# A change to a kernel

A Trainium2 kernel in raw Bass. Each change is traced through the code before it is run; then its result is given, and at the end why.

## The inputs

The reference program's inputs, by name, type and shape:

~~~text
x: float32 [8, 256, 144]
cond_1152: float32 [8, 144]
L0_cond_W_qkv: float32 [144, 432]
L0_cond_b_qkv: float32 [432]
L0_cond_W_proj: float32 [144, 144]
L0_cond_b_proj: float32 [144]
L0_cond_W_fc1: float32 [144, 576]
L0_cond_b_fc1: float32 [576]
L0_cond_W_fc2: float32 [576, 144]
L0_cond_b_fc2: float32 [144]
L0_cond_W_ada: float32 [144, 864]
L0_cond_b_ada: float32 [864]
L1_cond_P: float32 [144, 64]
L1_cond_W: float32 [2016, 144]
L1_cond_b: float32 [2016]
~~~

## The kernel

This version passes the check below. Parts that the changes do not touch are left out, as marked.

~~~python
from contextlib import ExitStack
import concourse.bass as bass
from concourse import mybir
F32 = mybir.dt.float32
BF16 = mybir.dt.bfloat16
ACT = mybir.ActivationFunctionType
ALU = mybir.AluOpType
AX = mybir.AxisListType
def cond_seq_program(nc, x, cond, w_qkv, b_qkv, w_proj, b_proj, w_fc1, b_fc1, w_fc2, b_fc2,
                     w_ada, b_ada, p_mat, w_rot, b_rot, out):
    B, L, C = x.shape
    H = 16
    D = C // H
    FF = w_fc1.shape[1]
    R = p_mat.shape[1]
    NV = w_rot.shape[0]
    LT = L // 128
    NT = B * LT
    CB = C - 128
    QC = 96
# ... lines 21 to 26 stand in the diff
    SQUARINGS = 14
    VR = 16
    VP = NV // VR
# ... lines 30 to 32 left out
    with ctx:
        def sb(name, shape, dt=F32):
            return ctx.enter_context(nc.sbuf_tensor(name, shape, dt))
# ... lines 36 to 41 left out
        ident = sb("ident", [128, 128])
        identb = sb("identb", [128, 128], BF16)
        half_i = sb("half_i", [R, B, R])
        ones_row = sb("ones_row", [1, 128])
# ... lines 46 to 52 stand in the diff
        wfc1_b = sb("wfc1_b", [CB + 1, FF])
        wfc2 = sb("wfc2", [97, FC, C])
        wada_a = sb("wada_a", [128, 6 * C])
        wada_b = sb("wada_b", [CB + 1, 6 * C])
        pa = sb("pa", [128, R])
        pbm = sb("pbm", [CB, R])
# ... lines 59 to 65 stand in the diff
        crec = sb("crec", [B, C])
        silu = sb("silu", [B, C + 1])
# ... lines 68 to 71 left out
        ms = sb("ms", [128, 2, 2 * C])
        vsb = wr[0:B, :, :].rearrange("b r k -> b (r k)")[:, 0:NV]
        up = sb("up", [R, B, R])
        aa = sb("aa", [R, B, 2, R])
# ... lines 76 to 81 stand in the diff
        gm = sb("gm", [R, 2 * R + 1])
        ew = sb("ew", [R, R])
        rp = sb("rp", [1, 1])
        linv = sb("linv", [R, R])
        linvT = sb("linvT", [R, R])
        pT = sb("pT", [R, C])
        qtu = sb("qtu", [R, C])
        qsq = sb("qsq", [R, C])
        qn = sb("qn", [R, 8])
# ... lines 91 to 100 stand in the diff
        mv = sb("mv", [128, NT, 2])
# ... lines 102 to 105 left out
        lnu = sb("lnu", [128, NT])
# ... lines 107 to 115 stand in the diff
        qs = sb("qs", [128, 2, H, L], BF16)
        ks = sb("ks", [128, 2, H, L], BF16)
        ve = sb("ve", [128, 2, LT, H, 32])
# ... lines 119 to 123 left out
        rden = sb("rden", [128, LT, H])
        otok = sb("otok", [128, LT, C + 1])
        oTa = sb("oTa", [128, L])
# ... lines 127 to 137 stand in the diff
        m7 = pb("m7", [128, 512])
        misc = {6: m6, 7: m7}
        S = {}
        def s(name):
            if name not in S:
                S[name] = sem(name)
            return S[name]
        A_STAGES = {"P": -1, "X": 0, "M": 1, "F": 2, "N": 3}
        A_USES = {6: [("qk01", "F"), ("tt0", "P"), ("qk2", "F"), ("oc", "P"), ("hT", "N"), ("nmT", "M")],
                  7: [("tt1", "P"), ("v", "M"), ("proj", "P"), ("oT0", "X"), ("oT1", "X"), ("oT2", "X"), ("oT3", "X")]}
        A_FIRST, A_LAST = -3, B
        B_STAGES = {"R": -1, "D": 0, "U": 1, "N": 2}
        B_USES = {6: [("x2T", "R"), ("hT", "N"), ("w", "R")], 7: [("fc2", "D"), ("z", "R")]}
        B_FIRST, B_LAST = -2, B
# ... lines 152 to 164 left out
            def filled(self, ins, name):
                ins.then_inc(s(f"bank{self.where[name][0]}_filled"), 1)
# ... lines 167 to 174 left out
            def drained(self, ins, name):
                ins.then_inc(s(f"bank{self.where[name][0]}_drained"), 1)
            def await_drain(self, eng, name, b):
                bank, k = self.at(name, b)
                eng.wait_ge(s(f"bank{bank}_drained"), k + 1)
        def settled(eng, name):
            eng.sem_inc(s(f"{name}_passed"), 1)
        UA = Shared(A_STAGES, A_USES, A_FIRST, {6: 0, 7: 0})
        UB = Shared(B_STAGES, B_USES, B_FIRST, {bank: (A_LAST - A_FIRST + 1) * len(names) for bank, names in A_USES.items()})
        def real(b):
            return not isinstance(b, int) or 0 <= b < B
        def later(b):
            return not isinstance(b, int) or b > 0
        def run(eng, first, last, lo, hi, turn):
            for t in range(first, lo):
                turn(t, t % 2)
            with eng.Fori(0, (hi - lo) // 2) as i:
                for u in range(2):
                    turn(i * 2 + (lo + u), (lo + u) % 2)
            for t in range(hi, last + 1):
                turn(t, t % 2)
        A_TURNS = (A_FIRST, A_LAST, 1, 5)
# ... lines 197 to 199 left out
        def _(sp):
# ... lines 201 to 216 left out
            sp.dma_start(wp_b[0:CB, :], w_proj[128:C, :]).then_inc(s("wp_loaded"), 16)
            sp.dma_start(wp_b[CB:CB + 1, :], b_proj.rearrange("(a n) -> a n", a=1)).then_inc(s("wp_loaded"), 16)
            sp.dma_start(wfc1_a[:, :], w_fc1[0:128, :]).then_inc(s("mlp_loaded"), 16)
            sp.dma_start(wfc1_b[0:CB, :], w_fc1[128:C, :]).then_inc(s("mlp_loaded"), 16)
# ... lines 221 to 226 stand in the diff
            for i, at in enumerate((2, 5)):
                sp.dma_start(gates[:, i, :, :], scr_ada[:, at * C:at * C + C].partition_broadcast(128)).then_inc(s("gates_loaded"), 16)
            sp.wait_ge(s("v_ready"), 4)
            sp.wait_ge(s("up_zeroed"), 1)
            at = 0
            for i in range(R - 1):
                n = R - 1 - i
                sp.dma_start(up[i:i + 1, :, i + 1:R], vsb[:, at:at + n], allow_slow_non_contiguous=(n == 1)).then_inc(s("up_loaded"), 16)
                at += n
            def modulation(b, slot, at, n):
                if later(n):
# ... lines 238 to 244 stand in the diff
            def turn_a(t, par):
                if real(t + 3):
                    modulation(t + 3, (par + 1) % 2, 0, t + 3)
                if real(t + 2):
                    b = t + 2
                    UA.await_drain(sp, "qk2", b)
                    settled(sp, "sp")
                    if later(b):
                        sp.wait_ge(s("stacks_loaded"), b * 96)
                        settled(sp, "sp")
                    sp.dma_start(scr_qk[0].rearrange("(c p) n -> p c n", p=QC), parts[:, 0, :, :]).then_inc(s("parts_written"), 16)
                    for i, name in enumerate(("mid_ready", "low_ready")):
                        sp.wait_ge(s(name), b + 1)
                        settled(sp, "sp")
                        sp.dma_start(scr_qk[i + 1].rearrange("(c p) n -> p c n", p=QC), parts[:, i + 1, :, :]).then_inc(s("parts_written"), 16)
                    sp.wait_ge(s("parts_written"), b * 48 + 48)
                    settled(sp, "sp")
                    if real(t):
                        sp.wait_ge(s("exp_done"), t * 8 + 10)
                        settled(sp, "sp")
                    qkv = scr_qk.rearrange("t (k d h) n -> t k d (h n)", k=2, d=D)
                    for stack, which, runs in ((qs, 0, Q_RUNS), (ks, 1, K_RUNS)):
                        row = 0
                        for part, n, repeat in runs:
                            src = qkv[part:part + n, which]
                            if repeat > 1:
                                src = src.to_broadcast([repeat, D, H * L])
                            rows = D * n * repeat
                            sp.dma_start(stack[row:row + rows, par, :, :].rearrange("p h l -> p (h l)"), src).then_inc(s("stacks_loaded"), 16)
                            row += rows
                if real(t + 1):
                    b = t + 1
                    UA.await_drain(sp, "nmT", b)
                    settled(sp, "sp")
                    sp.dma_start(qs[KS:KS + 2, (par + 1) % 2, :, :].rearrange("t h l -> t (h l)"), nmT[:, :]).then_inc(s("shift_loaded"), 16)
# ... lines 280 to 292 left out
        def _(pool):
            def zero_then_select(t, view, pattern, base, fill, name):
                nc.gpsimd.memset(t, 0.0).then_inc(s(name), 1)
                pool.wait_ge(s(name), 1)
                nc.gpsimd.affine_select(out=view, in_=view, compare_op=ALU.not_equal, fill=fill, base=base,
                                        pattern=pattern, channel_multiplier=1).then_inc(s(name), 1)
# ... lines 299 to 302 left out
            zero_then_select(gm[:, :], gm[:, R + 1:2 * R + 1], [[-1, R]], 0, 1.0, "gm_ready")
# ... lines 304 to 313 stand in the diff
            pool.wait_ge(s("stacks_zeroed"), 2)
# ... lines 315 to 317 left out
            pool.wait_ge(s("ve_zeroed"), 1)
# ... lines 319 to 361 stand in the diff
            act.sem_inc(s("exp_done"), 2)
# ... lines 363 to 365 left out
            nc.scalar.copy(siluT_a[:, :], ps[0][:, 0:B]).then_inc(s("siluT_ready"), 1)
# ... lines 367 to 372 left out
            for i in range(4):
                act.wait_ge(s("v_filled"), i + 1)
# ... lines 375 to 380 stand in the diff
                m = u.await_fill(act, "hT", b)
                if u is UA and (not isinstance(b, int) or b >= 2):
                    UA.await_drain(act, "v", b - 2)
# ... lines 384 to 390 stand in the diff
                    m = UA.await_fill(act, "qk01", b)
                    if later(b):
                        act.wait_ge(s("rest_ready"), b)
                        act.wait_ge(s("parts_written"), b * 48)
                    both = m[0:QC, :].rearrange("p (c l) -> p c l", c=2)
                    nc.scalar.copy(qk32[:, 0:2, :], both)
                    UA.drained(nc.scalar.copy(parts[:, 0, 0:2, :], both), "qk01")
                    m = UA.await_fill(act, "qk2", b)
                    nc.scalar.copy(qk32[:, 2, :], m[0:QC, 0:L])
                    UA.drained(nc.scalar.copy(parts[:, 0, 2, :], m[0:QC, 0:L]), "qk2")
                if real(t - 1):
                    m = UA.await_fill(act, "oc", t - 1)
                    nc.scalar.copy(oTa[:, :], m[:, 0:L])
                    UA.drained(nc.scalar.copy(oTb[:, :], m[0:CB + 1, L:2 * L]), "oc")
                def exps(g):
                    for mt in range(LT):
                        n = 2 * g + mt
                        act.wait_ge(s("scores_filled"), t * 8 + n + 1)
                        if mt == 0 and g >= 2:
                            UA.await_drain(act, f"oT{g - 2}", t)
                        nc.scalar.activation(pex[:, n % 4, :, :], pst[n % 2][:, :, :], ACT.Exp,
                                             scale=ATT_SCALE).then_inc(s("exp_done"), 1)
                def evac_oT(g):
                    m = UA.await_fill(act, f"oT{g}", t)
                    if g == 0 and later(t):
                        UA.await_drain(act, "tt1", t - 1)
                    UA.drained(nc.scalar.copy(oT[:, g, :], m[:, 0:L]), f"oT{g}")
                if real(t):
                    exps(0)
                    exps(1)
                    evac_oT(0)
                    exps(2)
                if real(t + 3):
                    evac_hT(UA, t + 3, (par + 1) % 2)
                if real(t):
                    evac_oT(1)
                    exps(3)
                    evac_oT(2)
                    evac_oT(3)
# ... lines 430 to 452 left out
        def _(dve):
            steps = [0]
            def then(ins, name="dve_step"):
                steps[0] += 1
                ins.then_inc(s("dve_step"), 1)
# ... lines 458 to 467 stand in the diff
            nc.vector.tensor_tensor(silu[:, 0:C], csb[:, :], crec[:, :], ALU.mult).then_inc(s("silu_ready"), 1)
# ... lines 469 to 478 left out
            def statistics(n):
# ... lines 480 to 489 left out
                then(nc.vector.tensor_tensor(lnu[:, :], lnt[:, :], lnv[:, :], ALU.mult))
                then(nc.vector.tensor_scalar(lnt[:, :], lnu[:, :], -0.5, 1.5, ALU.mult, ALU.add))
# ... lines 492 to 510 stand in the diff
            then(nc.vector.tensor_copy(qtu[:, :], pst[0][0:R, 0, 0:C]))
            then(nc.vector.tensor_tensor(qsq[:, :], qtu[:, :], qtu[:, :], ALU.mult))
            nc.vector.tensor_reduce(qn[:, 0:1], qsq[:, :], AX.X, ALU.add).then_inc(s("qn_ready"), 1)
# ... lines 514 to 518 left out
            then(nc.vector.tensor_tensor(qn[:, 6:7], qn[:, 5:6], qn[:, 2:3], ALU.mult))
            nc.vector.tensor_scalar(qt[:, :], qtu[:, :], qn[:, 6:7], None, ALU.mult).then_inc(s("qt_ready"), 1)
# ... lines 521 to 546 stand in the diff
            for i in range(2):
                nc.vector.tensor_scalar(aa[:, :, i, :], q0[:, :, :], (-1.0) ** i * 2.0 ** -SQUARINGS, None, ALU.mult).then_inc(s("aa_ready"), 1)
# ... lines 549 to 565 left out
            with dve.Fori(0, SQUARINGS) as j:
                for i in range(2):
                    dve.wait_ge(s("sq_filled"), j * 2 + i + 1)
                    e = ef[:, hB * i:hB * i + hB, :, :].rearrange("p b e n -> p (b e n)")
# ... lines 570 to 581 stand in the diff
                for t in range(LT):
                    i = b * LT + t
                    ins = nc.vector.tensor_scalar(hb[:, t, :], xin[:, bass.ds(i, 1), :].rearrange("p a c -> p (a c)"),
# ... lines 585 to 590 left out
            def turn_a(t, par):
# ... lines 592 to 599 left out
                def maxima(us):
                    for u in us:
                        k, lt = u // 2, u % 2
# ... lines 603 to 608 stand in the diff
                    if real(t - 1):
                        UA.await_drain(dve, "oT3", t - 1)
                    slot = (par + 1) % 2
                    UA.drained(nc.vector.tensor_copy(ve[:, slot, :, :, 0:D], m[:, 0:LT * C].rearrange("p (t h d) -> p t h d", t=LT, d=D)), "v")
                    maxima(range(4, 6))
                if real(t - 1):
# ... lines 615 to 627 stand in the diff
                    dve.wait_ge(s("max_done"), b * 16 + 18)
                    nc.vector.tensor_copy(nmb[:, :, 0, :], nm[:, :, :]).then_inc(s("shift_high"), 1)
                    dve.wait_ge(s("shift_high"), b + 1)
                    nc.vector.tensor_tensor(nmb[:, :, 1, :], nm[:, :, :], nmb[:, :, 0, :], ALU.subtract).then_inc(s("shift_ready"), 1)
                    m = UA.await_fill(dve, "nmT", b)
# ... lines 633 to 647 stand in the diff
                        dve.wait_ge(s("x2_ready"), t)
                    UB.drained(gated(m, t, 1), "fc2")
                if real(t - 1):
# ... lines 651 to 655 left out
                    slot = (par + 1) % 2
# ... lines 657 to 662 left out
        def _(pe):
# ... lines 664 to 690 left out
            for i in range(4):
                if i >= 2:
                    pe.wait_ge(s("v_ready"), i - 1)
                cols = slice(504 * i, 504 * i + 504)
# ... lines 695 to 697 left out
                mm(o, ones_row[0:1, 0:B], br[0:1, cols], start=False, stop=True).then_inc(s("v_filled"), 1)
            pe.wait_ge(s("p_loaded"), 32)
            tr(pst[1][0:R, 0, 0:128], pa[:, :], ident[:, :])
# ... lines 701 to 725 stand in the diff
            last.then_inc(s("upT_filled"), 1)
            pe.wait_ge(s("aa_ready"), 2)
            for b in range(B):
                last = mm(pst[1][0:R, b // 4, R * (b % 4):R * (b % 4) + R], aa[:, b, 1, :], aa[:, b, 0, :], start=True, stop=True)
# ... lines 730 to 734 left out
            for b in range(B):
                for e in range(2):
                    last = mm(ef_out(b, e), a2[:, b, :], qq[:, b, e, :], start=True, stop=True)
            last.then_inc(s("e0_filled"), 1)
            with pe.Fori(0, SQUARINGS) as j:
                for i in range(2):
                    pe.wait_ge(s("ef_step"), j * 2 + i + 1)
                    settled(pe, "pe")
                    for b in range(4 * i, 4 * i + 4):
# ... lines 744 to 758 stand in the diff
                    k = src.shape[2] - 128
                    last = tr(m[0:k, L + 128 * lt:L + 128 * lt + 128], src[:, lt, 128:128 + k], ident[:, :])
                return last
            def project(o, a, b, wa, wb):
# ... lines 763 to 771 stand in the diff
            pe.wait_ge(s("identb_ready"), 1)
            pe.wait_ge(s("wp_loaded"), 48)
            def turn_a(t, par):
# ... lines 775 to 779 left out
                def qk(name, chunks):
                    def make(b):
                        UA.await_drain(pe, "hT", b)
# ... lines 783 to 790 stand in the diff
                    def make(b):
                        UA.await_drain(pe, "oT3", b)
                        m = UA.claim(pe, f"tt{lt}", b)
                        for g in range(G):
                            last = tr(m[:, 128 * g:128 * g + 128], oT[:, g, 128 * lt:128 * lt + 128], ident[:, :])
                        UA.filled(last, f"tt{lt}")
                    use(f"tt{lt}", t - 1, make)
                def max_scores(us):
# ... lines 799 to 803 left out
                    for u in us:
                        k, lt = u // 2, u % 2
                        pe.wait_ge(s("max_done"), (t + 1) * 16 + u + 1)
                        for i in range(2):
                            hd = 2 * k + i
                            last = mm(ps[u % 2][:, L * i:L * i + L], qs[0:KS, slot, hd, 128 * lt:128 * lt + 128],
                                      ks[0:KS, slot, hd, :], start=True, stop=True)
                        last.then_inc(s("max_filled"), 1)
                def values(b):
                    slot = (par + 1) % 2
# ... lines 814 to 821 stand in the diff
                    m = UA.claim(pe, "oc", b)
                    UA.filled(two_chunks(m, otok), "oc")
                def projection(b):
                    UA.await_drain(pe, "oc", b)
                    m = UA.claim(pe, "proj", b)
                    for lt in range(LT):
                        rows = slice(128 * lt, 128 * lt + 128)
                        last = project(m[:, C * lt:C * lt + C], oTa[:, rows], oTb[:, rows], wp_a[:, :], wp_b[:, :])
# ... lines 830 to 884 left out
            run(pe, *A_TURNS, turn_a)
# ... lines 886 to 891 stand in the diff
                        make(b)
                    else:
                        UB.skip(pe, name, b)
                def up_projection():
                    b, slot = t + 1, (par + 1) % 2
                    if not real(b):
                        return
                    UB.await_drain(pe, "hT", b)
                    if not isinstance(b, int) or b >= 2:
                        pe.wait_ge(s("gelu_done"), b - 1)
# ... lines 902 to 908 stand in the diff
                    m = UB.claim(pe, "x2T", b)
                    UB.filled(two_chunks(m, x2c[:, (par + 1) % 2, :, :]), "x2T")
                def down_projection(b):
                    pe.wait_ge(s("gelu_done"), b + 1)
                    m = UB.claim(pe, "fc2", b)
                    for lt in range(LT):
                        for c in range(FC):
                            k = 97 if c == FC - 1 else 96
                            last = mm(m[:, C * lt:C * lt + C], gT[0:k, par, c, 128 * lt:128 * lt + 128], wfc2[0:k, c, :],
# ... lines 918 to 958 left out
~~~

## The check

Each version is built for the chip and then run in the instruction-level simulator with its race detector on. The run must end, and the outputs must be finite and agree with the reference within bounds. A version can fail by a data race, a semaphore race, a deadlock, NaN or inf, wrong values, a read of memory that it has not written, or a refusal by the build. The simulator fills memory that was never written with NaN and refuses most reads of bytes that still belong to an earlier tile.

## Change 1, to the kernel above

~~~diff
--- before.py
+++ after.py
@@ -21,6 +21,7 @@
     NQ = 2 * C // QC
     FC = FF // 96
     G = H // 4
+    SR = 6 * CB + 3
     KS = 96
     ATT_SCALE = float(D) ** -0.5
     ATT_EPS = 1e-6
@@ -46,7 +47,10 @@
         wqkv_a = sb("wqkv_a", [128, 3 * C])
         wqkv_b = sb("wqkv_b", [CB + 1, 3 * C])
         wqk_a = sb("wqk_a", [128, 2 * C])
-        wqk_b = sb("wqk_b", [CB + 1, 2 * C])
+        wqkv_r = sb("wqkv_r", [SR, 3 * C], BF16)
+        wfc1_r = sb("wfc1_r", [SR, FF], BF16)
+        wqk_r = sb("wqk_r", [SR, 2 * C], BF16)
+        wpart = sb("wpart", [CB + 1, 3, 3 * C + FF], BF16)
         wp_a = sb("wp_a", [128, C])
         wp_b = sb("wp_b", [CB + 1, C])
         wfc1_a = sb("wfc1_a", [128, FF])
@@ -59,7 +63,8 @@
         wr = sb("wr", [VP, VR, C])
         br = sb("br", [1, NV])
         wrT_a = sb("wrT_a", [128, NV])
-        wrT_b = sb("wrT_b", [CB, NV])
+        late = sb("late", [128, NV])
+        wrT_b = late[0:CB, :]
         csb = sb("csb", [B, C])
         cexp = sb("cexp", [B, C])
         cden = sb("cden", [B, C])
@@ -76,6 +81,7 @@
         a2 = sb("a2", [R, B, R])
         q0 = sb("q0", [R, B, R])
         qq = sb("qq", [R, B, 2, R])
+        wrest = qq[0:CB + 1, :, :, :].rearrange("p b t r -> p (b t r)")[:, 0:3 * C + FF]
         ef = sb("ef", [R, B, 2, R])
         efs = sb("efs", [R, B, R])
         fq = sb("fq", [R, B, C])
@@ -91,10 +97,15 @@
         qt = sb("qt", [R, C])
         qa = sb("qa", [128, R])
         qb = sb("qb", [CB, R])
-        sm = sb("sm", [R, 2, R + 1])
-        ew2 = sb("ew2", [R, 2, R])
-        sg = sb("sg", [1, R])
-        st1 = sb("st1", [1, 4])
+        q1 = sb("q1", [R, R])
+        q1m = sb("q1m", [R, R])
+        q1r = sb("q1r", [R, R])
+        q1u = sb("q1u", [R, R])
+        pm = sb("pm", [R, R])
+        sgn = sb("sgn", [R, 8])
+        srow = sb("srow", [R, R])
+        sdia = sb("sdia", [R, R])
+        scol = sb("scol", [R, 1])
         ss = sb("ss", [R, R])
         xin = sb("xin", [128, NT, C])
         bst = sb("bst", [128, NT, 6])
@@ -107,9 +118,11 @@
         rstd = sb("rstd", [128, NT])
         hb = sb("hb", [128, LT, C])
         hs = sb("hs", [128, LT, C])
-        h = sb("h", [128, LT, C + 1])
+        h = sb("h", [128, LT, C])
+        hr = sb("hr", [128, LT, SR], BF16)
+        hrest = sb("hrest", [128, LT, 2, CB])
         hTa = sb("hTa", [128, 2, L])
-        hTb = sb("hTb", [CB + 1, 2, L])
+        hTr = sb("hTr", [SR, 2, L], BF16)
         qk32 = sb("qk32", [QC, NQ, L])
         qkr = sb("qkr", [QC, NQ, L])
         parts = sb("parts", [QC, 3, NQ, L], BF16)
@@ -127,11 +140,11 @@
         oTb = sb("oTb", [CB + 1, L])
         res = sb("res", [128, LT, C])
         gT = pex[0:97, :, :, :].rearrange("p a b l -> p (a b) l")[:, 0:12, :].rearrange("p (s c) l -> p s c l", s=2)
-        x2Ta = sb("x2Ta", [128, L])
-        x2Tb = sb("x2Tb", [CB, L])
-        zT = sb("zT", [R, L])
-        x2c = sb("x2c", [128, 2, LT, C])
-        osb = sb("osb", [128, 2, LT, C])
+        x2Ta = late[:, 0:L]
+        x2Tb = late[0:CB, L:2 * L]
+        zT = late[0:R, 2 * L:3 * L]
+        x2c, osb = (late[:, at:at + 2 * LT * C].rearrange("p (s t c) -> p s t c", s=2, t=LT)
+                    for at in (3 * L, 3 * L + 2 * LT * C))
         ps = [pb(f"ps{i}", [128, 512]) for i in range(2)]
         pst = [pb(f"pst{i}", [128, 4, L]) for i in range(2)]
         m6 = pb("m6", [128, 512])
@@ -221,6 +234,11 @@
             sp.dma_start(wfc1_b[CB:CB + 1, :], b_fc1.rearrange("(a n) -> a n", a=1)).then_inc(s("mlp_loaded"), 16)
             sp.dma_start(wfc2[0:96, :, :], w_fc2.rearrange("(c p) n -> p c n", p=96)).then_inc(s("mlp_loaded"), 16)
             sp.dma_start(wfc2[96:97, FC - 1, :], b_fc2.rearrange("(a n) -> a n", a=1)).then_inc(s("mlp_loaded"), 16)
+            sp.wait_ge(s("wpart_ready"), 3)
+            for dst, at, n in ((wqkv_r, 0, 3 * C), (wfc1_r, 3 * C, FF)):
+                for i, part in enumerate((0, 1, 2, 0, 1, 0)):
+                    sp.dma_start(dst[CB * i:CB * i + CB, :], wpart[0:CB, part, at:at + n]).then_inc(s("wstack_loaded"), 16)
+                sp.dma_start(dst[6 * CB:SR, :], wpart[CB:CB + 1, :, at:at + n]).then_inc(s("wstack_loaded"), 16)
             sp.wait_ge(s("ada_ready"), 2)
             sp.dma_start(scr_ada, ada[:, :]).then_inc(s("ada_written"), 16)
             sp.wait_ge(s("ada_written"), 16)
@@ -238,7 +256,7 @@
                     sp.wait_ge(s("ms_loaded"), n * 16)
                     settled(sp, "sp")
                 if not isinstance(n, int) or n >= 2:
-                    sp.wait_ge(s("h_ready"), n - 1)
+                    sp.wait_ge(s("h_step"), n * 5 - 5)
                 settled(sp, "sp")
                 sp.dma_start(ms[:, slot, :], scr_ada[bass.ds(b, 1), at:at + 2 * C].rearrange("a n -> (a n)").partition_broadcast(128)
                              ).then_inc(s("ms_loaded"), 16)
@@ -304,10 +322,9 @@
             zero_then_select(ew[:, :], ew[:, :], [[-1, R]], -1, 1.0, "ew_ready")
             pool.wait_ge(s("ew_ready"), 2)
             nc.gpsimd.memset(ew[0:1, R - 1:R], 1.0).then_inc(s("ew_ready"), 1)
-            zero_then_select(ew2[:, :, :], ew2[:, :, :], [[0, 2], [-1, R]], -1, 1.0, "ew2_ready")
-            nc.gpsimd.memset(sm[:, :, :], 0.0).then_inc(s("sm_zeroed"), 1)
+            nc.gpsimd.memset(sgn[:, :], -1.0).then_inc(s("exponent_set"), 1)
             zero_then_select(half_i[:, :, :], half_i[:, :, :], [[0, B], [-1, R]], 0, 0.5, "half_ready")
-            nc.gpsimd.memset(h[:, :, C:C + 1], 1.0).then_inc(s("h_one"), 1)
+            nc.gpsimd.memset(hr[:, :, 6 * CB:SR], 1.0).then_inc(s("h_one"), 1)
             nc.gpsimd.memset(otok[:, :, C:C + 1], 1.0).then_inc(s("h_one"), 1)
             nc.gpsimd.memset(qs[:, :, :, :], 0.0).then_inc(s("stacks_zeroed"), 1)
             nc.gpsimd.memset(ks[0:KS, :, :, :], 0.0).then_inc(s("stacks_zeroed"), 1)
@@ -319,43 +336,35 @@
             nc.gpsimd.memset(ve[:, :, :, :, D:D + 1], 1.0).then_inc(s("ve_zeroed"), 1)
             pool.wait_ge(s("ident_ready"), 2)
             nc.gpsimd.tensor_copy(identb[:, :], ident[:, :]).then_inc(s("identb_ready"), 1)
-            pool.sem_inc(s("x1_ready"), 1)
+            pool.wait_ge(s("exponent_set"), 1)
+            pool.wait_ge(s("q_ready"), 2)
+            with pool.Fori(0, R) as j:
+                def step(ins, k):
+                    ins.then_inc(s("sign_step"), 1)
+                    pool.wait_ge(s("sign_step"), j * 11 + k)
+                    if k in (1, 3):
+                        settled(pool, "sign_step")
+                col = bass.ds(j, 1)
+                step(nc.gpsimd.tensor_tensor(q1m[:, :], q1[:, :], ident[0:R, col].to_broadcast([R, R]), ALU.mult), 1)
+                step(nc.gpsimd.partition_all_reduce(q1r[:, :], q1m[:, :], R, bass.bass_isa.ReduceOp.add), 2)
+                step(nc.gpsimd.tensor_copy(sgn[:, 1:2], q1r[:, col]), 3)
+                step(nc.gpsimd.tensor_scalar(sgn[:, 2:3], sgn[:, 1:2], 0.0, 0.5, ALU.is_ge, ALU.subtract), 4)
+                nc.gpsimd.tensor_tensor(pm[:, col], q1r[:, col], sgn[:, 2:3], ALU.add).then_inc(s("pivot_kept"), 1)
+                step(nc.gpsimd.tensor_tensor(sgn[:, 3:4], sgn[:, 1:2], sgn[:, 2:3], ALU.add), 5)
+                step(nc.gpsimd.tensor_tensor(sgn[:, 4:5], sgn[:, 3:4], sgn[:, 3:4], ALU.mult), 6)
+                step(nc.gpsimd.tensor_tensor(sgn[:, 5:6], sgn[:, 4:5], sgn[:, 0:1], ALU.pow), 7)
+                step(nc.gpsimd.tensor_tensor(sgn[:, 6:7], sgn[:, 5:6], sgn[:, 3:4], ALU.mult), 8)
+                step(nc.gpsimd.tensor_tensor(sgn[:, 7:8], q1[:, col], sgn[:, 6:7], ALU.mult), 9)
+                step(nc.gpsimd.tensor_tensor(q1u[:, :], q1r[:, :], sgn[:, 7:8].to_broadcast([R, R]), ALU.mult), 10)
+                step(nc.gpsimd.tensor_tensor(q1[:, :], q1[:, :], q1u[:, :], ALU.subtract), 11)
             def wide(v):
                 return v.unsqueeze(1).to_broadcast([128, LT, C])
-            def modulate(n, slot, u, b):
-                pool.wait_ge(s("normed"), n + 1)
-                pool.wait_ge(s("ms_loaded"), n * 16 + 16)
-                if later(n):
-                    pool.wait_ge(s("h_ready"), n)
-                nc.gpsimd.tensor_tensor(hs[:, :, :], hb[:, :, :], wide(ms[:, slot, C:2 * C]), ALU.mult).then_inc(s("scaled"), 1)
-                pool.wait_ge(s("scaled"), n + 1)
-                if later(b):
-                    u.await_drain(pool, "hT", b - 1)
-                nc.gpsimd.tensor_tensor(h[:, :, 0:C], hs[:, :, :], wide(ms[:, slot, 0:C]), ALU.add).then_inc(s("h_ready"), 1)
-            def turn_a(t, par):
-                if real(t + 2):
-                    b = t + 2
-                    UA.await_drain(pool, "qk2", b)
-                    nc.gpsimd.tensor_tensor(qkr[:, :, :], qk32[:, :, :], parts[:, 0, :, :], ALU.subtract).then_inc(s("rest_ready"), 1)
-                    pool.wait_ge(s("mid_ready"), b + 1)
-                    if later(b):
-                        pool.wait_ge(s("parts_written"), b * 48)
-                    nc.gpsimd.tensor_tensor(parts[:, 2, :, :], qkr[:, :, :], parts[:, 1, :, :], ALU.subtract).then_inc(s("low_ready"), 1)
-                if real(t + 3):
-                    modulate(t + 3, (par + 1) % 2, UA, t + 3)
-                if real(t - 1):
-                    UA.await_drain(pool, "proj", t - 1)
-                    xb = xin[:, bass.ds((t - 1) * LT, LT), :]
-                    nc.gpsimd.tensor_tensor(xb, xb, res[:, :, :], ALU.add).then_inc(s("x1_ready"), 1)
             def turn_b(t, par):
                 if real(t):
                     UB.await_drain(pool, "fc2", t)
                     if not isinstance(t, int) or t >= 2:
                         pool.wait_ge(s("out_ready"), t - 1)
                     nc.gpsimd.tensor_tensor(x2c[:, par, :, :], xin[:, bass.ds(t * LT, LT), :], res[:, :, :], ALU.add).then_inc(s("x2_ready"), 1)
-                if real(t + 2):
-                    modulate(t + 2 + B, par, UB, t + 2)
-            run(pool, *A_TURNS, turn_a)
             run(pool, *B_TURNS, turn_b)
         @block.scalar
         def _(act):
@@ -375,6 +384,12 @@
                 nc.scalar.copy(vsb[:, 504 * i:504 * i + 504], misc[6 + i % 2][0:B, 0:504]).then_inc(s("v_ready"), 1)
             act.wait_ge(s("lnv_ready"), 1)
             nc.scalar.activation(lns[:, :], lnv[:, :], ACT.Sqrt).then_inc(s("lns_ready"), 1)
+            act.wait_ge(s("gm_ready"), 2)
+            act.sem_inc(s("inv_step"), 1)
+            with act.Fori(0, R // 8) as i:
+                for u in range(8):
+                    act.wait_ge(s("elim_filled"), i * 16 + 2 * u + 2)
+                    nc.scalar.copy(gm[:, R + 1:2 * R + 1], pst[1][0:R, 0, 0:R]).then_inc(s("inv_step"), 1)
             act.wait_ge(s("qn_ready"), 1)
             nc.scalar.activation(qn[:, 1:2], qn[:, 0:1], ACT.Sqrt).then_inc(s("qn_root"), 1)
             def evac_hT(u, b, slot):
@@ -384,7 +399,7 @@
                 if u is UB and (not isinstance(b, int) or b >= 2):
                     act.wait_ge(s("fc1_filled"), b - 1)
                 nc.scalar.copy(hTa[:, slot, :], m[:, 0:L])
-                u.drained(nc.scalar.copy(hTb[:, slot, :], m[0:CB + 1, L:2 * L]), "hT")
+                u.drained(nc.scalar.copy(hTr[:, slot, :], m[0:SR, L:L + L // 2].bitcast(BF16)), "hT")
             def turn_a(t, par):
                 if real(t + 2):
                     b = t + 2
@@ -458,10 +473,11 @@
                 dve.wait_ge(s("dve_step"), steps[0])
             dve.sem_inc(s("max_done"), 2)
             dve.wait_ge(s("wqkv_loaded"), 48)
-            for src, dst in ((wqkv_a, wqk_a), (wqkv_b, wqk_b)):
+            def by_channel(src, dst):
                 for k in range(2):
                     nc.vector.tensor_copy(dst[:, C * k:C * k + C].rearrange("p (d h) -> p d h", h=H),
                                           src[:, C * k:C * k + C].rearrange("p (h d) -> p d h", d=D)).then_inc(s("wqk_ready"), 1)
+            by_channel(wqkv_a, wqk_a)
             dve.wait_ge(s("cexp_ready"), 1)
             then(nc.vector.tensor_scalar(cden[:, :], cexp[:, :], 1.0, None, ALU.add))
             then(nc.vector.reciprocal(crec[:, :], cden[:, :]))
@@ -492,19 +508,34 @@
                 then(nc.vector.tensor_tensor(rstd[:, :], lnt[:, :], lnr[:, :], ALU.mult))
             dve.wait_ge(s("x_loaded"), 32)
             statistics(1)
+            dve.wait_ge(s("wqkv_loaded"), 48)
+            dve.wait_ge(s("mlp_loaded"), 80)
+            for w, at, n in ((wqkv_b, 0, 3 * C), (wfc1_b, 3 * C, FF)):
+                cols = slice(at, at + n)
+                then(nc.vector.tensor_copy(wpart[:, 0, cols], w[:, :]))
+                then(nc.vector.tensor_tensor(wrest[:, cols], w[:, :], wpart[:, 0, cols], ALU.subtract))
+            then(nc.vector.tensor_copy(wpart[:, 1, :], wrest[:, :]))
+            nc.vector.tensor_tensor(wpart[:, 2, :], wrest[:, :], wpart[:, 1, :], ALU.subtract).then_inc(s("wpart_ready"), 3)
             dve.wait_ge(s("gm_ready"), 2)
             dve.wait_ge(s("gram_filled"), 1)
             then(nc.vector.tensor_copy(gm[:, 0:R], pst[0][0:R, 0, 0:R]))
-            nc.vector.tensor_copy(pT[:, :], pst[1][0:R, 0, 0:C]).then_inc(s("gm_step"), 1)
+            nc.vector.tensor_copy(pT[:, :], pst[1][0:R, 0, 0:C]).then_inc(s("pT_ready"), 1)
             dve.wait_ge(s("ew_ready"), 3)
-            with dve.Fori(0, R) as j:
-                dve.wait_ge(s("gm_step"), j + 1)
-                nc.vector.reciprocal(rp[:, :], gm[0:1, 0:1]).then_inc(s("pivot"), 1)
-                dve.wait_ge(s("pivot"), j + 1)
-                nc.vector.tensor_scalar(ew[0:1, 0:R - 1], gm[0:1, 1:R], rp[0:1, 0:1], -1.0, ALU.mult, ALU.mult).then_inc(s("ew_set"), 1)
-                dve.wait_ge(s("elim_filled"), j + 1)
-                nc.vector.tensor_copy(gm[:, 0:R], pst[0][0:R, 0, 1:R + 1])
-                nc.vector.tensor_copy(gm[:, R + 1:2 * R + 1], pst[0][0:R, 0, R + 1:2 * R + 1]).then_inc(s("gm_step"), 1)
+            then(nc.vector.reciprocal(rp[:, :], gm[0:1, 0:1]))
+            nc.vector.tensor_scalar(ew[0:1, 0:R - 1], gm[0:1, 1:R], rp[0:1, 0:1], -1.0, ALU.mult, ALU.mult).then_inc(s("ew_set"), 1)
+            state = pst[0][0:R, 0, 1:R + 1]
+            def eliminated(i, u):
+                dve.wait_ge(s("elim_filled"), i * 16 + 2 * u + 1)
+                nc.vector.reciprocal(rp[:, :], state[0:1, 0:1]).then_inc(s("pivot"), 1)
+                dve.wait_ge(s("elim_filled"), i * 16 + 2 * u + 2)
+                nc.vector.tensor_copy(gm[:, 0:R], state)
+                dve.wait_ge(s("pivot"), i * 8 + u + 1)
+                nc.vector.tensor_scalar(ew[0:1, 0:R - 1], state[0:1, 1:R], rp[0:1, 0:1], -1.0, ALU.mult, ALU.mult).then_inc(s("ew_set"), 1)
+            with dve.Fori(0, R // 8 - 1) as i:
+                for u in range(8):
+                    eliminated(i, u)
+            for u in range(7):
+                eliminated(R // 8 - 1, u)
             dve.wait_ge(s("linvT_filled"), 1)
             nc.vector.tensor_copy(linvT[:, :], pst[1][0:R, 0, 0:R]).then_inc(s("linvT_ready"), 1)
             dve.wait_ge(s("qtu_filled"), 1)
@@ -521,26 +552,7 @@
             dve.wait_ge(s("q_filled"), 1)
             then(nc.vector.tensor_copy(qa[:, :], pst[1][:, 0, 0:R]))
             nc.vector.tensor_copy(qb[:, :], pst[1][0:CB, 0, R:2 * R]).then_inc(s("q_ready"), 1)
-            dve.wait_ge(s("sm_zeroed"), 1)
-            dve.wait_ge(s("ew2_ready"), 2)
-            nc.vector.tensor_copy(sm[:, 0, 0:R], qa[0:R, :]).then_inc(s("sm_step"), 1)
-            nc.vector.tensor_copy(sm[:, 1, 0:R], qt[:, 0:R]).then_inc(s("sm_step"), 1)
-            with dve.Fori(0, R) as j:
-                dve.wait_ge(s("sm_step"), j * 2 + 2)
-                nc.vector.tensor_scalar(st1[0:1, 0:1], sm[0:1, 0, 0:1], 0.0, 2.0, ALU.is_ge, ALU.mult).then_inc(s("sign_step"), 1)
-                dve.wait_ge(s("sign_step"), j * 3 + 1)
-                nc.vector.tensor_scalar(sg[0:1, bass.ds(j, 1)], st1[0:1, 0:1], 1.0, None, ALU.subtract)
-                nc.vector.scalar_tensor_tensor(out=st1[0:1, 1:2], in0=sm[0:1, 0, 0:1], scalar=-1.0, in1=st1[0:1, 0:1],
-                                               op0=ALU.add, op1=ALU.add).then_inc(s("sign_step"), 1)
-                dve.wait_ge(s("sign_step"), j * 3 + 2)
-                nc.vector.reciprocal(st1[0:1, 2:3], st1[0:1, 1:2]).then_inc(s("sign_step"), 1)
-                dve.wait_ge(s("sign_step"), j * 3 + 3)
-                nc.vector.tensor_scalar(ew2[0:1, :, 0:R - 1], sm[0:1, :, 1:R], st1[0:1, 2:3], -1.0, ALU.mult, ALU.mult).then_inc(s("ew2_set"), 1)
-                dve.wait_ge(s("sign_filled"), j + 1)
-                nc.vector.tensor_copy(sm[:, :, 0:R], pst[0][0:R, 0:2, 1:R + 1]).then_inc(s("sm_step"), 2)
-            dve.sem_inc(s("signs_done"), 1)
-            dve.wait_ge(s("ss_filled"), 1)
-            then(nc.vector.tensor_copy(ss[:, :], pst[1][0:R, 0, 0:R]))
+            nc.vector.tensor_scalar(q1[:, :], qa[0:R, :], 0.5, None, ALU.mult).then_inc(s("q_ready"), 1)
             dve.wait_ge(s("upT_filled"), 1)
             upT = pst[0][0:R, 0:2, :].rearrange("p a (b n) -> p (a b) n", n=R)
             then(nc.vector.tensor_tensor(q0[:, :, :], up[:, :, :], upT, ALU.subtract))
@@ -570,12 +582,44 @@
                     nc.vector.scalar_tensor_tensor(out=e, in0=e, scalar=2.0, in1=pst[i][0:R, 0:2, :].rearrange("p a n -> p (a n)"),
                                                    op0=ALU.mult, op1=ALU.add).then_inc(s("ef_step"), 1)
             dve.wait_ge(s("ef_step"), 2 * SQUARINGS + 2)
-            nc.vector.tensor_tensor(efs[:, :, :], ef[:, :, 1, :], ss[:, :].unsqueeze(1).to_broadcast([R, B, R]), ALU.mult).then_inc(s("efs_ready"), 1)
-            for i in range(3):
-                n = min(3, B - 3 * i)
-                dve.wait_ge(s("fq_filled"), i + 1)
-                nc.vector.tensor_copy(fq[:, 3 * i:3 * i + n, :], pst[i % 2][0:R, 0:2, :].rearrange("p a l -> p (a l)")[:, 0:n * C]
-                                      .rearrange("p (b n) -> p b n", n=C)).then_inc(s("fq_ready"), 1)
+            def rotated_basis():
+                dve.wait_ge(s("pivot_kept"), R)
+                then(nc.vector.tensor_scalar(sdia[:, :], pm[:, :], 0.0, 2.0, ALU.is_ge, ALU.mult))
+                then(nc.vector.tensor_scalar(srow[:, :], sdia[:, :], 1.0, None, ALU.subtract))
+                then(nc.vector.tensor_tensor(sdia[:, :], srow[:, :], ident[0:R, 0:R], ALU.mult))
+                then(nc.vector.tensor_reduce(scol[:, :], sdia[:, :], AX.X, ALU.add))
+                then(nc.vector.tensor_scalar(ss[:, :], srow[:, :], scol[:, 0:1], None, ALU.mult))
+                nc.vector.tensor_tensor(efs[:, :, :], ef[:, :, 1, :], ss[:, :].unsqueeze(1).to_broadcast([R, B, R]), ALU.mult).then_inc(s("efs_ready"), 1)
+                for i in range(3):
+                    n = min(3, B - 3 * i)
+                    dve.wait_ge(s("fq_filled"), i + 1)
+                    nc.vector.tensor_copy(fq[:, 3 * i:3 * i + n, :], pst[i % 2][0:R, 0:2, :].rearrange("p a l -> p (a l)")[:, 0:n * C]
+                                          .rearrange("p (b n) -> p b n", n=C)).then_inc(s("fq_ready"), 1)
+            dve.wait_ge(s("wstack_loaded"), 14 * 16)
+            by_channel(wqkv_r, wqk_r)
+            def wide(v):
+                return v.unsqueeze(1).to_broadcast([128, LT, C])
+            def modulate(n, slot, u, b):
+                dve.wait_ge(s("normed"), n + 1)
+                dve.wait_ge(s("ms_loaded"), n * 16 + 16)
+                nc.vector.tensor_tensor(hs[:, :, :], hb[:, :, :], wide(ms[:, slot, C:2 * C]), ALU.mult).then_inc(s("scaled"), 1)
+                dve.wait_ge(s("scaled"), n + 1)
+                if later(b):
+                    u.await_drain(dve, "hT", b - 1)
+                nc.vector.tensor_tensor(h[:, :, :], hs[:, :, :], wide(ms[:, slot, 0:C]), ALU.add).then_inc(s("h_step"), 1)
+                rem = h[:, :, 128:C]
+                def stacked(first, count):
+                    return hr[:, :, CB * first:CB * (first + count)].rearrange("p t (i c) -> p t i c", c=CB)
+                def repeated(v, count):
+                    return v.unsqueeze(2).to_broadcast([128, LT, count, CB])
+                dve.wait_ge(s("h_step"), n * 5 + 1)
+                nc.vector.tensor_copy(stacked(0, 3), repeated(rem, 3)).then_inc(s("h_step"), 1)
+                dve.wait_ge(s("h_step"), n * 5 + 2)
+                nc.vector.tensor_tensor(hrest[:, :, 0, :], rem, hr[:, :, 0:CB], ALU.subtract).then_inc(s("h_step"), 1)
+                dve.wait_ge(s("h_step"), n * 5 + 3)
+                nc.vector.tensor_copy(stacked(3, 2), repeated(hrest[:, :, 0, :], 2)).then_inc(s("h_step"), 1)
+                dve.wait_ge(s("h_step"), n * 5 + 4)
+                nc.vector.tensor_tensor(hr[:, :, 5 * CB:6 * CB], hrest[:, :, 0, :], hr[:, :, 3 * CB:4 * CB], ALU.subtract).then_inc(s("h_step"), 1)
             def normalise(b, n):
                 if later(n):
                     dve.wait_ge(s("scaled"), n)
@@ -603,6 +647,16 @@
                         dve.wait_ge(s("max_filled"), (t + 1) * 16 + u + 1)
                         nc.vector.tensor_reduce(nm[:, lt, 2 * k:2 * k + 2], ps[u % 2][:, :].rearrange("p (h l) -> p h l", h=2),
                                                 AX.X, ALU.max, negate=True).then_inc(s("max_done"), 1)
+                if real(t + 2):
+                    b = t + 2
+                    UA.await_drain(dve, "qk2", b)
+                    nc.vector.tensor_tensor(qkr[:, :, :], qk32[:, :, :], parts[:, 0, :, :], ALU.subtract).then_inc(s("rest_ready"), 1)
+                    dve.wait_ge(s("rest_ready"), b + 1)
+                    if later(b):
+                        dve.wait_ge(s("parts_written"), b * 48)
+                    nc.vector.tensor_copy(parts[:, 1, :, :], qkr[:, :, :]).then_inc(s("mid_ready"), 1)
+                    dve.wait_ge(s("mid_ready"), b + 1)
+                    nc.vector.tensor_tensor(parts[:, 2, :, :], qkr[:, :, :], parts[:, 1, :, :], ALU.subtract).then_inc(s("low_ready"), 1)
                 if real(t + 1):
                     maxima(range(4))
                     m = UA.await_fill(dve, "v", t + 1)
@@ -615,13 +669,12 @@
                     m = UA.await_fill(dve, "proj", t - 1)
                     dve.wait_ge(s("x1_ready"), t)
                     UA.drained(gated(m, t - 1, 0), "proj")
-                if real(t + 2):
-                    dve.wait_ge(s("rest_ready"), t + 3)
-                    if later(t + 2):
-                        dve.wait_ge(s("parts_written"), (t + 2) * 48)
-                    nc.vector.tensor_copy(parts[:, 1, :, :], qkr[:, :, :]).then_inc(s("mid_ready"), 1)
+                    UA.await_drain(dve, "proj", t - 1)
+                    xb = xin[:, bass.ds((t - 1) * LT, LT), :]
+                    nc.vector.tensor_tensor(xb, xb, res[:, :, :], ALU.add).then_inc(s("x1_ready"), 1)
                 if real(t + 3):
                     normalise(t + 3, t + 3)
+                    modulate(t + 3, (par + 1) % 2, UA, t + 3)
                 if real(t + 1):
                     b = t + 1
                     maxima(range(6, 16))
@@ -633,15 +686,19 @@
                     if later(b):
                         dve.wait_ge(s("shift_loaded"), b * 16)
                     UA.drained(nc.vector.tensor_copy(nmT[:, :], m[0:2 * H, 0:L // 2].bitcast(BF16)), "nmT")
+            dve.sem_inc(s("x1_ready"), 1)
             dve.wait_ge(s("gates_loaded"), 32)
             dve.wait_ge(s("ve_zeroed"), 2)
+            dve.wait_ge(s("h_one"), 2)
             run(dve, *A_TURNS, turn_a)
             dve.wait_ge(s("x1_ready"), B + 1)
             statistics(2)
             nc.vector.memset(gT[96:97, :, :, :], 1.0).then_inc(s("gT_one"), 1)
+            rotated_basis()
             def turn_b(t, par):
                 if real(t + 2):
                     normalise(t + 2, t + 2 + B)
+                    modulate(t + 2 + B, par, UB, t + 2)
                 if real(t):
                     m = UB.await_fill(dve, "fc2", t)
                     if later(t):
@@ -701,25 +758,22 @@
             tr(pst[1][0:R, 0, 128:C], pbm[:, :], ident[0:CB, 0:CB])
             mm(pst[0][0:R, 0, 0:R], pa[:, :], pa[:, :], start=True, stop=False)
             mm(pst[0][0:R, 0, 0:R], pbm[:, :], pbm[:, :], start=False, stop=True).then_inc(s("gram_filled"), 1)
-            with pe.Fori(0, R) as j:
-                pe.wait_ge(s("ew_set"), j + 1)
-                settled(pe, "pe")
-                mm(pst[0][0:R, 0, 0:2 * R + 1], ew[:, :], gm[:, :], start=True, stop=True).then_inc(s("elim_filled"), 1)
-            pe.wait_ge(s("gm_step"), R + 1)
+            pe.wait_ge(s("pT_ready"), 1)
+            with pe.Fori(0, R // 8) as i:
+                for u in range(8):
+                    pe.wait_ge(s("ew_set"), i * 8 + u + 1)
+                    settled(pe, "pe")
+                    mm(pst[0][0:R, 0, 0:R + 1], ew[:, :], gm[:, 0:R + 1], start=True, stop=True).then_inc(s("elim_filled"), 1)
+                    pe.wait_ge(s("inv_step"), i * 8 + u + 1)
+                    settled(pe, "pe")
+                    mm(pst[1][0:R, 0, 0:R], ew[:, :], gm[:, R + 1:2 * R + 1], start=True, stop=True).then_inc(s("elim_filled"), 1)
+            pe.wait_ge(s("inv_step"), R + 1)
             tr(pst[1][0:R, 0, 0:R], gm[:, R + 1:2 * R + 1], ident[0:R, 0:R]).then_inc(s("linvT_filled"), 1)
             pe.wait_ge(s("linvT_ready"), 1)
             mm(pst[0][0:R, 0, 0:C], linvT[:, :], pT[:, :], start=True, stop=True).then_inc(s("qtu_filled"), 1)
             pe.wait_ge(s("qt_ready"), 1)
             tr(pst[1][:, 0, 0:R], qt[:, 0:128], ident[0:R, 0:R])
             tr(pst[1][0:CB, 0, R:2 * R], qt[:, 128:C], ident[0:R, 0:R]).then_inc(s("q_filled"), 1)
-            with pe.Fori(0, R) as j:
-                pe.wait_ge(s("ew2_set"), j + 1)
-                settled(pe, "pe")
-                mm(pst[0][0:R, 0, 0:R + 1], ew2[:, 1, :], sm[:, 0, :], start=True, stop=True)
-                mm(pst[0][0:R, 1, 0:R + 1], ew2[:, 0, :], sm[:, 1, :], start=True, stop=True).then_inc(s("sign_filled"), 1)
-            pe.wait_ge(s("signs_done"), 1)
-            pe.wait_ge(s("sm_step"), 2 * R + 2)
-            mm(pst[1][0:R, 0, 0:R], sg[:, :], sg[:, :], start=True, stop=True).then_inc(s("ss_filled"), 1)
             pe.wait_ge(s("up_loaded"), 16 * (R - 1))
             for b in range(B):
                 last = tr(pst[0][0:R, b // 4, R * (b % 4):R * (b % 4) + R], up[:, b, :], ident[0:R, 0:R])
@@ -744,15 +798,16 @@
                         mm(ef_out(b, 0), ef[:, b, 1, :], ef[:, b, 0, :], start=True, stop=True)
                         last = mm(ef_out(b, 1), ef[:, b, 0, :], ef[:, b, 1, :], start=True, stop=True)
                     last.then_inc(s("sq_filled"), 1)
-            pe.wait_ge(s("efs_ready"), 1)
-            for i in range(3):
-                if i == 2:
-                    pe.wait_ge(s("fq_ready"), 1)
-                for b in range(3 * i, min(3 * i + 3, B)):
-                    o = pst[i % 2][0:R, 0:2, :].rearrange("p a l -> p (a l)")
-                    last = mm(o[:, C * (b - 3 * i):C * (b - 3 * i) + C], efs[:, b, :], qt[:, :], start=True, stop=True)
-                last.then_inc(s("fq_filled"), 1)
-            pe.wait_ge(s("fq_ready"), 3)
+            def rotate_basis():
+                pe.wait_ge(s("efs_ready"), 1)
+                for i in range(3):
+                    if i == 2:
+                        pe.wait_ge(s("fq_ready"), 1)
+                    for b in range(3 * i, min(3 * i + 3, B)):
+                        o = pst[i % 2][0:R, 0:2, :].rearrange("p a l -> p (a l)")
+                        last = mm(o[:, C * (b - 3 * i):C * (b - 3 * i) + C], efs[:, b, :], qt[:, :], start=True, stop=True)
+                    last.then_inc(s("fq_filled"), 1)
+                pe.wait_ge(s("fq_ready"), 3)
             def two_chunks(m, src):
                 for lt in range(LT):
                     tr(m[:, 128 * lt:128 * lt + 128], src[:, lt, 0:128], ident[:, :])
@@ -763,9 +818,12 @@
                 mm(o, a, wa, start=True, stop=False)
                 return mm(o, b, wb, start=False, stop=True)
             def transpose_h(u, b, n):
-                pe.wait_ge(s("h_ready"), n + 1)
+                pe.wait_ge(s("h_step"), n * 5 + 5)
                 m = u.claim(pe, "hT", b)
-                u.filled(two_chunks(m, h), "hT")
+                for lt in range(LT):
+                    tr(m[:, 128 * lt:128 * lt + 128], h[:, lt, 0:128], ident[:, :])
+                    last = tr(m[0:SR, L + 64 * lt:L + 64 * lt + 64].bitcast(BF16), hr[:, lt, :], identb[:, :])
+                u.filled(last, "hT")
             pe.wait_ge(s("h_one"), 2)
             pe.wait_ge(s("wqk_ready"), 4)
             pe.wait_ge(s("stacks_zeroed"), 3)
@@ -783,8 +841,8 @@
                         m = UA.claim(pe, name, b)
                         for c in chunks:
                             cols = slice(QC * c, QC * c + QC)
-                            last = project(m[0:QC, (c % 2) * L:(c % 2) * L + L], wqk_a[:, cols], wqk_b[:, cols],
-                                           hTa[:, par, :], hTb[:, par, :])
+                            last = project(m[0:QC, (c % 2) * L:(c % 2) * L + L], wqk_a[:, cols], wqk_r[:, cols],
+                                           hTa[:, par, :], hTr[:, par, :])
                         UA.filled(last, name)
                     use(name, t + 2, make)
                 def by_token(lt):
@@ -814,8 +872,8 @@
                     m = UA.claim(pe, "v", b)
                     for lt in range(LT):
                         rows = slice(128 * lt, 128 * lt + 128)
-                        last = project(m[:, C * lt:C * lt + C], hTa[:, slot, rows], hTb[:, slot, rows],
-                                       wqkv_a[:, 2 * C:3 * C], wqkv_b[:, 2 * C:3 * C])
+                        last = project(m[:, C * lt:C * lt + C], hTa[:, slot, rows], hTr[:, slot, rows],
+                                       wqkv_a[:, 2 * C:3 * C], wqkv_r[:, 2 * C:3 * C])
                     UA.filled(last, "v")
                 def channels(b):
                     UA.await_drain(pe, "tt1", b)
@@ -886,6 +944,7 @@
             pe.wait_ge(s("mlp_loaded"), 80)
             pe.wait_ge(s("gT_one"), 1)
             pe.wait_ge(s("exp_done"), 8 * B + 2)
+            rotate_basis()
             def turn_b(t, par):
                 def use(name, b, make):
                     if real(b):
@@ -902,7 +961,7 @@
                     for c in range(FC):
                         o = pst[slot][0:96, c, :] if c < 4 else ps[slot][0:96, L * (c - 4):L * (c - 4) + L]
                         cols = slice(96 * c, 96 * c + 96)
-                        last = project(o, wfc1_a[:, cols], wfc1_b[:, cols], hTa[:, slot, :], hTb[:, slot, :])
+                        last = project(o, wfc1_a[:, cols], wfc1_r[:, cols], hTa[:, slot, :], hTr[:, slot, :])
                     last.then_inc(s("fc1_filled"), 1)
                 def x2_channels(b):
                     pe.wait_ge(s("x2_ready"), b + 1)
~~~

### Trace

**Step 1. Hunks in order.** Sizes from the code: three qk chunks of 96 give C=144, CB=16, SR=99; L=256, LT=2, R=64, NV=2016, FF=576, B=8.
- Declarations: bf16 stacks `wqkv_r`, `wfc1_r`, `wqk_r`, `hr`, `hTr`; `wpart`; `wrest` over `qq`; `late` holding `wrT_b`, then `x2Ta`, `x2Tb`, `zT`, `x2c`, `osb`; sign buffers `q1`, `pm`, `sgn`.
- SP: 14 stack DMAs; `h_ready` becomes `h_step`.
- Pool: sign loop in, A-turn and `modulate` out.
- Act: inverse-half copies on `inv_step`; `hTr` evacuation.
- DVE: `wpart`, new elimination, `rotated_basis` after A, `modulate`, `rest/mid/low`, x1 add.
- PE: split elimination, sign matmuls gone, `rotate_basis` after A, bf16 transposes and second halves.

**Step 2. Space.** Weights: 864+1152+576+6048 less 1152 = +7488 bytes per partition. Signs: 7·256+36 less 520+512+256+16 = +524. Activations: −8+396+256+1024−2048 = −380. Moved into `late`: −(3·1024+2·2304) = −7680. The net is −48 bytes, so the total does not grow. In `late`, 3·256+2·576 = 1920 columns fit 2016; `wrest` needs 1008 of `qq`'s 1024.

**Step 3. Weight stack.** `wpart` parts 0, 1, 2 cover both column ranges for 17 rows. Each `then` waits, and the last write posts `wpart_ready` by 3, so all parts are written when SP passes. Rows: six blocks of 16 plus three bias rows = 99, all filled. The bias source is [1,3,n] against [3,n]; `up[i:i+1, :, i+1:R]` from `vsb[:, at:at+n]` is the same pairing in reverse, and the later source dims step inside one partition, as the SBUF page of the Trainium skill demands. `wstack_loaded` ends at 14·16=224, the awaited value and the full one. PE's `wqk_ready` wait of 4 needs the second `by_channel`, which follows that wait, so `wqkv_r` and `wfc1_r` are covered too.

Can the SP wait close a cycle? It needs `wqkv_loaded`, `mlp_loaded`=5·16 (all five issued above it), and `statistics(1)`. The x load and the ada lines are left out; no printed wait of DVE before `wpart` depends on a later SP instruction.

**Step 4. Values of the stack.** Weight parts are (0,1,2,0,1,0); `stacked(0,3)` is the high part three times, `stacked(3,2)` the middle twice, then low. The products are hi·(0,1,2), mid·(0,1), low·0, the leading terms. Ones in columns 96:99 meet the three bias parts. No wrong factor appears.

**Step 5. Elimination.** Trip 0: `ew_set`=1, PE writes `pst[0]` columns 0:65, `elim_filled`=1; `inv_step`=1 comes from `act.sem_inc`; the second matmul writes `pst[1]`, `elim_filled`=2. DVE's reciprocal at 1 reads `pst[0]` while PE writes `pst[1]`, a different bank. At 2, DVE overwrites `gm[:, 0:R]` and then `ew`, after both matmuls have read them. Act writes columns 65:129, disjoint from PE's next read 0:65.

Middle, i=3, u=4: PE waits `ew_set` 29 and `inv_step` 29; `elim_filled` reaches 58, DVE waits 57 and 58 and `pivot` 29. Last: DVE makes 1+56+7=64 `ew_set`; PE waits 64; Act ends `inv_step` at 65, which PE awaits before the transpose. Does `ew_set` cover the unsignalled `gm` copy before it? The VectorE page says the next op does not start until the pipe empties, so the later signal follows it. Counts agree.

**Step 6. Sign loop.** Halved matrix: pivot/2 + s/2 is `sgn[3]`; squared, to the power −1, times itself gives its reciprocal, and the square keeps the base positive. The update `q1r*q1[:,col]/sgn3` is half of the old row·col/(p+s). Trip 0 waits 1..11, trip 31 waits 342..352, trip 63 ends at 704. Each cross-step read on Pool sits behind a semaphore wait, which the GPSIMD page requires between cores.

The unwaited instruction is the `pm[:, col]` write: it reads `q1r` and `sgn[2]`, next overwritten at steps 2 and 4 of the following trip. Could an overwrite overtake it? Each core runs its share in order, and step 5's completion is awaited on all eight cores, so `pm`'s share is done. `pm` columns are disjoint, and DVE waits `pivot_kept` ≥ 64. The Trainium skill does not say whether Pool takes `pow` in a tensor-tensor op; nothing printed refuses it. `ss[p,j]=s_p·s_j`, as the removed outer product gave.

**Step 7. Moved basis.** The last squaring reads of `pst` by DVE must precede A's scores; PE waits `wqk_ready` 4, given after DVE's `ef_step` wait. In the B prologue PE has `exp_done` 66 before writing `pst`, and `fq_ready` 3 before fc1. DVE posts `gT_one` before `rotated_basis`, so PE reaches `rotate_basis`. No cycle.

**Step 8. modulate on DVE.** n=0 waits `h_step` 1..4 and ends at 5; n=7 ends at 40; n=15 at 80. PE waits n·5+5. SP for n=2 waits 5, meaning item 0 is done with its `ms` slot. `h` and `hr` overwrite only after hT of b−1 is drained. The first B item is behind A's last `proj` and v fills on the same engine. All six blocks plus the ones are written before the transpose. The outputs `[0:99, L+64*lt...]` are 128 bf16 elements, unit step, even and word-aligned, the safe case on the PSUM page; `hTr` takes 256. Each matmul has matching operand types.

**Step 9. DVE's new place for rest.** In turn t it awaits the drain of qk2(t+2) before the first four maxima. Act drains qk01 and qk2 first in its turn, needing `rest_ready` b and `parts_written` b·48, both from turn t−1. Bank 6 runs qk01, tt0, qk2, so tt0's drain must come earlier; it is not in any printed line, and DVE lines 592 to 599 at the start of the turn are left out, as is PE's call order (830 to 884). PE emitting maxima with u≥2 before qk2 would deadlock, but no printed line shows that. At t=−2, b=0: rest, mid, low each reach 1, SP writes three parts. At t=3, b=5: `parts_written` 240 is from the previous turn. At t=8 no qk remains.

**Step 10. x1.** `dve.sem_inc(s("x1_ready"), 1)` gives 1; item b waits b+1, then awaits its own drain before the add; B+1=9 at the end. Pool in B reads `xin` after the `fc2` drain, which DVE posts later. `late` is rewritten only in B, far behind the `v_filled` reads.

**Step 11. Weighing.** No printed line yields a fault. The riskiest access is DVE's early `UA.await_drain(dve, "qk2", b)`; as printed it is met by Act's opening copy `UA.drained(nc.scalar.copy(parts[:, 0, 2, :], ...), "qk2")`. The residue is the unseen PE order and Pool's `pow`. The forecast is a pass.

Verdict before the run: it passes the check (chance of passing: 75 in 100).

### Result

The version passed the check.

## Why change 1 passed

A near version produced NaN or inf:

~~~text
NonfiniteError: rp has 1 nonfinite elements, 100%
~~~

From that version to this one:

~~~diff
--- before.py
+++ after.py
@@ -524,13 +524,17 @@
             then(nc.vector.reciprocal(rp[:, :], gm[0:1, 0:1]))
             nc.vector.tensor_scalar(ew[0:1, 0:R - 1], gm[0:1, 1:R], rp[0:1, 0:1], -1.0, ALU.mult, ALU.mult).then_inc(s("ew_set"), 1)
-            with dve.Fori(0, R // 8) as i:
+            state = pst[0][0:R, 0, 1:R + 1]
+            def eliminated(i, u):
+                dve.wait_ge(s("elim_filled"), i * 16 + 2 * u + 1)
+                nc.vector.reciprocal(rp[:, :], state[0:1, 0:1]).then_inc(s("pivot"), 1)
+                dve.wait_ge(s("elim_filled"), i * 16 + 2 * u + 2)
+                nc.vector.tensor_copy(gm[:, 0:R], state)
+                dve.wait_ge(s("pivot"), i * 8 + u + 1)
+                nc.vector.tensor_scalar(ew[0:1, 0:R - 1], state[0:1, 1:R], rp[0:1, 0:1], -1.0, ALU.mult, ALU.mult).then_inc(s("ew_set"), 1)
+            with dve.Fori(0, R // 8 - 1) as i:
                 for u in range(8):
-                    state = pst[0][0:R, 0, 1:R + 1]
-                    dve.wait_ge(s("elim_filled"), i * 16 + 2 * u + 1)
-                    nc.vector.reciprocal(rp[:, :], state[0:1, 0:1]).then_inc(s("pivot"), 1)
-                    dve.wait_ge(s("elim_filled"), i * 16 + 2 * u + 2)
-                    nc.vector.tensor_copy(gm[:, 0:R], state)
-                    dve.wait_ge(s("pivot"), i * 8 + u + 1)
-                    nc.vector.tensor_scalar(ew[0:1, 0:R - 1], state[0:1, 1:R], rp[0:1, 0:1], -1.0, ALU.mult, ALU.mult).then_inc(s("ew_set"), 1)
+                    eliminated(i, u)
+            for u in range(7):
+                eliminated(R // 8 - 1, u)
             dve.wait_ge(s("linvT_filled"), 1)
             nc.vector.tensor_copy(linvT[:, :], pst[1][0:R, 0, 0:R]).then_inc(s("linvT_ready"), 1)
@@ -765,5 +769,4 @@
                     mm(pst[1][0:R, 0, 0:R], ew[:, :], gm[:, R + 1:2 * R + 1], start=True, stop=True).then_inc(s("elim_filled"), 1)
             pe.wait_ge(s("inv_step"), R + 1)
-            pe.wait_ge(s("ew_set"), R + 1)
             tr(pst[1][0:R, 0, 0:R], gm[:, R + 1:2 * R + 1], ident[0:R, 0:R]).then_inc(s("linvT_filled"), 1)
             pe.wait_ge(s("linvT_ready"), 1)
~~~

The elimination could most easily break on its last trip. `gm` is zeroed whole, its diagonal fill starts at column R+1, and each trip writes only `gm[:, 0:R]` and `gm[:, R+1:2 * R + 1]`, so column 64 stays zero. Taking `state = pst[0][0:R, 0, 1:R + 1]` shifts one more zero column in per elimination. After 64 eliminations nothing else is left, so `state[0:1, 0:1]` is 0.

PE still needs 64 eliminations, but only 64 pivots exist. One reciprocal and one `ew_set` come before the loop. `dve.Fori(0, R // 8 - 1)` adds 56 and `for u in range(7)` adds 7: 64 in all, the last pivot being read after elimination 63.

The near version looped `R // 8` times over 8, making 65. Its last reciprocal followed elimination 64 and divided by zero, which fits "rp has 1 nonfinite elements, 100%": `rp` is [1, 1]. The message names no trip, so the trip follows from the code. That version also held the PE wait `pe.wait_ge(s("ew_set"), R + 1)`. With 64 increments a wait for 65 could not be met, so it had to go, and it did. `inv_step` still reaches 65, from one `sem_inc` and 64 copies. The rule, one reciprocal per real pivot, comes from the code.

The trace in hindsight. Step 5 decided it by the count "1+56+7=64", checked against PE's waits only; that a 65th reciprocal would meet a zero pivot was not seen, and step 11 ranked the `qk2` wait as riskiest.

Step 5 is false in closing the unsignalled `gm` copy with "the next op does not start until the pipe empties": the same VectorE page calls this gap "not a data-visibility fence" and says a next op that is not held starts earlier. The checker accepted the order; the chip was not run.

Step 9 rested on left-out lines (DVE's turn start, PE's order, the drain of `tt0`). Step 6 left Pool's `pow` open. The result settles both for the build and the simulator. The other counts recompute.

To carry over. When a loop is rotated so that each trip prepares the next pivot, count the reciprocals as well as the semaphore values. The trip after the last elimination has no pivot, and its operand here is zero.
